# A change to a kernel

A Trainium2 kernel in Tile. Each change is traced through the code before it is run; then its result is given, and at the end why.

## The inputs

From the reference program:

~~~python
kernel_name = 'mk_adj_preln_d1_adj_256_c98efe'
def setup_inputs(seed: int = 0):
    np.random.seed(seed)
    _w = jnp.asarray
    def _rec_inputs():
        import jax
        import jax.numpy as jnp
        _gk = jax.random.key(seed)
        x = 7.22e-05 + 1 * jax.random.normal(jax.random.fold_in(_gk, 1), (32, 512, 256), jnp.float32)
        _w = (1.0 + jnp.arange(512, dtype=jnp.float32)) ** -0.5
        _w = _w / _w.mean()
        _pij = jnp.clip(0.0625 * _w[:, None] * _w[None, :], 0.0, 1.0)
        _a = jax.random.uniform(jax.random.fold_in(_gk, 2), (32, 512, 512)) < _pij
        _a = jnp.logical_or(_a, jnp.swapaxes(_a, -1, -2))
        _a = jnp.logical_or(_a, jnp.eye(512, dtype=bool))
        _af = _a.astype(jnp.float32)
        adj = _af
        return x, adj
    x, adj = _rec_inputs()
    def _L0_gnn_setup():
        import jax, jax.numpy as jnp
        import numpy as np
        from jax import lax
        DIM = 256
        EPS = 1e-05
        def _bn(h, g, b, m, v):
            scale = g / jnp.sqrt(v + EPS)
            return h * scale[None, :, None] + (b - m * scale)[None, :, None]
        def _conv1d(h, w, pad):
            return lax.conv_general_dilated(h, w, window_strides=(1,), padding=[(pad, pad)], dimension_numbers=('NCH', 'OIH', 'NCH'))
        key = jax.random.key(seed)
        ks = jax.random.split(key, 16)
        bs, n, d = (16, 2048, DIM)
        s = 0.05
        return {'x': jax.random.normal(ks[0], (bs, n, d), jnp.float32), 'mask': jnp.ones((bs, n, n), jnp.float32), 'w_se': jax.random.normal(ks[1], (3, d), jnp.float32) * s, 'b_se': jnp.zeros((3,), jnp.float32), 'conv1_w': jax.random.normal(ks[2], (d, d, 1), jnp.float32) * s, 'bn1_g': jnp.ones((d,), jnp.float32), 'bn1_b': jnp.zeros((d,), jnp.float32), 'bn1_m': jnp.zeros((d,), jnp.float32), 'bn1_v': jnp.ones((d,), jnp.float32), 'conv2_w': jax.random.normal(ks[3], (d, d, 17), jnp.float32) * s, 'bn2_g': jnp.ones((d,), jnp.float32), 'bn2_b': jnp.zeros((d,), jnp.float32), 'bn2_m': jnp.zeros((d,), jnp.float32), 'bn2_v': jnp.ones((d,), jnp.float32), 'w_msg': jax.random.normal(ks[4], (d, d), jnp.float32) * s, 'b_msg': jnp.zeros((d,), jnp.float32), 'w_ih': jax.random.normal(ks[5], (3 * d, 2 * d), jnp.float32) * s, 'b_ih': jnp.zeros((3 * d,), jnp.float32), 'w_hh': jax.random.normal(ks[6], (3 * d, d), jnp.float32) * s, 'b_hh': jnp.zeros((3 * d,), jnp.float32)}
    _L0_gnn_all = _L0_gnn_setup()
    _L0_gnn_in = {k: v for k, v in _L0_gnn_all.items() if k in ('w_se', 'b_se', 'conv1_w', 'bn1_g', 'bn1_b', 'bn1_m', 'bn1_v', 'conv2_w', 'bn2_g', 'bn2_b', 'bn2_m', 'bn2_v', 'w_msg', 'b_msg', 'w_ih', 'b_ih', 'w_hh', 'b_hh', )}
    del _L0_gnn_all
    return {
        "x": x,
        "adj": adj,
        "L0_gnn_w_se": _L0_gnn_in["w_se"],
        "L0_gnn_b_se": _L0_gnn_in["b_se"],
        "L0_gnn_conv1_w": _L0_gnn_in["conv1_w"],
        "L0_gnn_bn1_g": _L0_gnn_in["bn1_g"],
        "L0_gnn_bn1_b": _L0_gnn_in["bn1_b"],
        "L0_gnn_bn1_m": _L0_gnn_in["bn1_m"],
        "L0_gnn_bn1_v": _L0_gnn_in["bn1_v"],
        "L0_gnn_conv2_w": _L0_gnn_in["conv2_w"],
        "L0_gnn_bn2_g": _L0_gnn_in["bn2_g"],
        "L0_gnn_bn2_b": _L0_gnn_in["bn2_b"],
        "L0_gnn_bn2_m": _L0_gnn_in["bn2_m"],
        "L0_gnn_bn2_v": _L0_gnn_in["bn2_v"],
        "L0_gnn_w_msg": _L0_gnn_in["w_msg"],
        "L0_gnn_b_msg": _L0_gnn_in["b_msg"],
        "L0_gnn_w_ih": _L0_gnn_in["w_ih"],
        "L0_gnn_b_ih": _L0_gnn_in["b_ih"],
        "L0_gnn_w_hh": _L0_gnn_in["w_hh"],
        "L0_gnn_b_hh": _L0_gnn_in["b_hh"],
    }
~~~

## The kernel

This version passes the check below. Parts that the changes do not touch are left out, as marked.

~~~python
from contextlib import ExitStack
import concourse.bass as bass
import concourse.tile as tile
from concourse import mybir
from concourse.masks import make_identity
from concourse._compat import with_exitstack
F32 = mybir.dt.float32
AF = mybir.ActivationFunctionType
ALU = mybir.AluOpType
PSUM = bass.MemoryType.PSUM
P = 128
EPS = 1e-5
# ... lines 13 to 27 left out
Q = 18
# ... lines 29 to 33 left out
LEAD = 9
# ... lines 35 to 54 left out
):
    nc = tc.nc
    B, N, D = x.shape
    NT = N // P
    ND = D // P
# ... lines 60 to 76 left out
        for k, end in MADE.get(name, {}).items():
# ... lines 78 to 82 left out
        at = 0.0
# ... lines 84 to 89 left out
        at = 0.0
# ... lines 91 to 109 left out
    class Pool:
        def __init__(self, pool, bufs, on_dram=False):
            self.pool, self.bufs, self.on_dram, self.rings = pool, bufs, on_dram, {}
            self.made, self.born = [], 0.0
        def tile(self, shape, dtype, **more):
            t = self.pool.tile(shape, dtype, **more)
            self.made.append(t.tensor.name)
            BORN[t.tensor.name] = self.born
            if self.on_dram:
                ON_DRAM.add(t.tensor.name)
            elif "name" in more:
                ring = self.rings.setdefault(more["name"], [])
                n = more.get("bufs", self.bufs)
                if len(ring) >= n:
                    BORN[t.tensor.name] = released(ring[-n]) + HAND
                ring.append(t.tensor.name)
            return t
        def over(self):
            return max(map(released, self.made)) + HAND
        def free(self, name, bufs=None):
# ... lines 130 to 136 left out
    front = pool_of(ctx, "front", 2)
# ... lines 138 to 145 left out
    def elements(t):
        n = 1
        for k in t.shape[1:]:
            n *= k
        return n
    FLOW, LANES = [], {}
    class Engine:
        def __init__(self, name, engine, fixed, each, tail):
            self.name, self.engine, self.free = name, engine, 0.9
            self.fixed, self.each, self.tail = fixed, each, tail
        def dma_start(self, dst, src, **more):
            run = 4 * min(dst.ap[-1][1], src.ap[-1][1])
            name = "P" if self.name == "POOL" else "H"
            lanes = LANES.setdefault(name, [0.0] * 8)
            at = max(self.free, after("DMA", [dst], [src]), lanes[0])
            if name == "P":
                issue = 1.1 if run < 512 else 0.78 if run == 1024 else 0.55
            else:
                issue = 0.53 if run < 512 else 0.43 if run == 1024 else 0.37
            self.free = at + issue
            rate = 150e3 if run < 512 else 330e3
            flow = (self.free + 1.85, 4 * elements(dst) * dst.shape[0] / rate)
            FLOW.append(flow)
            FLOW.sort()
            del FLOW[:-96]
            end = 0.0
            for arrives, cost in FLOW:
                end = max(end, arrives) + cost
                if (arrives, cost) == flow:
                    break
            lanes.pop(0)
            lanes.append(end)
            note("DMA", [dst], [src], end)
            self.engine.dma_start(dst, src, **more)
            return end
        def __getattr__(self, op):
            def issue(*tiles, **more):
                some = [t for t in tiles if hasattr(t, "ap")]
                given = [v for k, v in more.items() if k in ("bias", "scale") and hasattr(v, "ap")]
                at = max(self.free, after(self.name, some[:1], some[1:] + given))
                wide = some[0].ap[-1][0] > 8 and self.name == "ACT"
                each = self.each * (2.2 if wide else 1.0)
                fixed = 0.13 if op == "memset" else self.fixed
                self.free = at + fixed + each * max(elements(t) for t in some) + 0.1 * len(given)
                note(self.name, some[:1], some[1:] + given, self.free + self.tail)
                getattr(self.engine, op)(*tiles, **more)
            return issue
    dve, act = Engine("DVE", nc.vector, 0.066, 0.00106, 0.085), Engine("ACT", nc.scalar, 0.05, 0.00087, 0.12)
    pool, sp = Engine("POOL", nc.gpsimd, 1.1, 0.0003, 0.0), Engine("SP", nc.sync, 0.0, 0.0, 0.0)
    narrow = False
    def on_pe(out, ins, took):
        nonlocal now
        now = max(now, after("PE", [out], ins)) + took
        note("PE", [out], ins, now + 0.163)
# ... lines 200 to 206 stand in the diff
        nonlocal narrow
        on_pe(ps, [a], 0.11 + 0.1 * narrow)
        narrow = False
        nc.tensor.transpose(ps, a, ident)
    def keep_warm(n):
        nonlocal now
        for _ in range(n):
            now += 0.11
            nc.tensor.transpose(unused[:, :P], ident, ident)
    def matmul_sum(ps, pairs):
        for i, (lhsT, rhs) in enumerate(pairs):
            matmul(ps, lhsT, rhs, start=(i == 0), stop=(i == len(pairs) - 1))
    def bank():
        return gps.tile([P, N], F32, name="ps_g")
    LATER = []
    def later(t, f):
        LATER.append((t, f))
        LATER.sort(key=lambda e: e[0])
    def settle():
        while LATER:
            LATER.pop(0)[1]()
    STORES = []
    def store_at(t, dst, src):
        todo = [lambda: pool.dma_start(dst, src)]
        def run():
            if todo:
                todo.pop()()
        STORES.append(run)
        later(t, run)
    def settle_stores():
        while STORES:
            STORES.pop(0)()
    XS, HT, HB, HR, HR_AT, HG, XN, XR = {}, {}, {}, {}, {}, {}, {}, {}
    NORMS, NORM_AT = {}, {}
    HD = {b: dram.tile([P, ND, N], F32, name=f"hd{b}") for b in range(B)}
    XD_ = {b: dram.tile([N, D], F32, name=f"xd{b}") for b in range(TURNED, B)}
    CD = {b: dram.tile([P, ND, N], F32, name=f"cd{b}") for b in range(B)}
    ND_ = {(b, d): dram.tile([P, N], F32, name=f"nd{b}_{d}") for b in range(B) for d in range(ND)}
    begun = told = 0
    def fetch(b, xs=None):
        if xs is None:
            pool_ = prep if b % 2 and b < TURNED else front
            xs = pool_.tile([P, NT, D], F32, name="x_sb" if pool_ is front else "x_odd", bufs=1)
        XS[b] = xs
        step = NT // 2 if b == 0 else NT
        for c in range(0, NT, step):
# ... lines 253 to 260 left out
    def load_row(b):
        if b not in HR:
            settle_stores()
            HR[b] = front.tile([P, ND, N], F32, name="hT", bufs=2)
            sp.dma_start(HR[b], HD[b])
            HR_AT[b] = done(HR[b])
    def load_graph(b):
        if b < B and b not in HG and begun > b:
            settle_stores()
            HG[b] = front.tile([P, ND, N], F32, name="hTg", bufs=1)
# ... lines 271 to 283 left out
    def residual(b):
        if b not in XC or b in RES or now < max(XC_AT.get(b, 1e9), HB_AT.get(b, 1e9)):
            return
        dve.tensor_tensor(XC[b], XC[b], HB[b], op=ALU.add)
# ... lines 288 to 299 left out
    prep_ctx = ExitStack()
    prep = pool_of(prep_ctx, "prep", 1)
    fetch(0)
    fetch(1)
    vec = const.tile([P, _NCOL], F32, name="vec")
    sp.dma_start(vec, vecs)
    w1 = const.tile([P, ND, D], F32, name="w1")
    sp.dma_start(w1, conv1_w)
    wraw = prep.tile([P, ND, 2, 3, 3, D], F32, name="wraw")
    pool.memset(wraw[:, :, 0, 0, 0, :], 0.0)
    wflat = wraw.rearrange("p i a b c o -> p i (a b c) o")
    wmsg = const.tile([P, ND, D + 3], F32, name="wmsg")
    bmsg = const.tile([P, D + 3], F32, name="bmsg")
    ident = const.tile([P, P], F32, name="ident")
    make_identity(nc, ident)
    mhalf = const.tile([P, 4], F32, name="mhalf")
    pool.memset(mhalf, -0.5)
    def rsqrt(dst, var):
        n = dst.shape[-1]
        t = front.tile([P, 4], F32, name="veps")
        dve.tensor_scalar(t[:, :n], var, EPS, None, op0=ALU.add)
        pool.tensor_tensor(dst, t[:, :n], mhalf[:, :n], op=ALU.pow)
    def bn_affine(name):
        g, bb, m, v = (vec[:, _COL[f"{name}_{k}"] : _COL[f"{name}_{k}"] + ND] for k in "gbmv")
        sc = const.tile([P, ND], F32, name=f"{name}_scale")
        sh = const.tile([P, ND], F32, name=f"{name}_shift")
        rs = front.tile([P, ND], F32, name="bn_rs", bufs=1)
        rsqrt(rs, v)
        dve.tensor_tensor(sc, g, rs, op=ALU.mult)
        t = front.tile([P, ND], F32, name="bn_t", bufs=1)
        dve.tensor_tensor(t, m, sc, op=ALU.mult)
        dve.tensor_tensor(sh, bb, t, op=ALU.subtract)
        return sc, sh
    h1 = const.tile([P, Q * RV], F32, name="h1")
    def input_of(g):
        return h1[:, : Q * sizes(g)[3]].rearrange("p (q i v) -> p q i v", q=Q, i=ND)
    def zeros(g):
        at = input_of(g)
        for b in range(B + 1):
            v = U * b - STARTS[g]
            if 0 <= v <= sizes(g)[0]:
                pool.memset(at[:, : Q if v == sizes(g)[0] else LEAD, :, v : v + 1], 0.0)
                if v > 0:
                    pool.memset(at[:, Q - 1 : Q, :, v - 1 : v], 0.0)
    zeros(0)
# ... lines 345 to 356 stand in the diff
            for k in range(self.asked, min(self.asked + more, NT * B)):
                b, c = k // NT, k % NT
                m = self.masks[b, c] = front.tile([P, N], F32, name="m_sb", bufs=4)
                rows = adj[b].rearrange("(k i) m -> i k m", i=32)
                if b < TURNED:
                    sp.dma_start(m, adj[b, c * P : (c + 1) * P, :])
                for g in range(P // 32 if b >= TURNED else 0):
                    at = c * P + 32 * g
                    sp.dma_start(
                        m[32 * g : 32 * g + 32, :].rearrange("i (k j) -> i k j", j=32),
                        rows[:, :, at : at + 32],
                    )
                self.asked = k + 1
    gr = Graphs()
    def norm(b):
        xs = XS[b]
        st = front.tile([P, NT, 6], F32, name="st")
        mv = front.tile([P, NT, 2], F32, name="mv")
        rstd = front.tile([P, NT], F32, name="rstd")
        shift = front.tile([P, NT], F32, name="shift")
        step = NT // 2 if b == 0 else NT
        for c in range(NT):
            dve.bn_stats(st[:, c, :], xs[:, c, :])
            dve.bn_aggr(mv[:, c, :], st[:, c, :])
            if (c + 1) % step == 0:
                rsqrt(rstd[:, c + 1 - step : c + 1], mv[:, c + 1 - step : c + 1, 1])
            if c % 2:
                yield dve.free + 2.0 if c == NT - 1 else 0.0
        for c0 in range(0, NT, step):
            k = slice(c0, c0 + step)
            dve.scalar_tensor_tensor(
                shift[:, k], mv[:, k, 0], -1.0, rstd[:, k], op0=ALU.mult, op1=ALU.mult
            )
            yield dve.free + 0.2
            for c in range(c0, c0 + step):
                act.activation(
                    xs[:, c, :], xs[:, c, :], AF.Identity if b < TURNED else AF.Relu,
                    bias=shift[:, c : c + 1], scale=rstd[:, c : c + 1],
                )
                if c % 2:
                    yield act.free + LAG
    def norm_some(b):
        if now < NORM_AT[b] or act.free > now + BUSY:
            return False
        NORM_AT[b] = next(NORMS[b], NORM_AT[b])
        if NORMS[b].gi_frame is None:
            del NORMS[b]
        return True
    def norm_t(b, d):
        xn = XS[b]
        if d == 0:
            settle_stores()
            HT[b] = front.tile([P, ND, N], F32, name="hT", bufs=2)
        ps = bank()
        for c in range(NT):
            turn(ps[:, c * P : (c + 1) * P], xn[:, c, d * P : (d + 1) * P])
# ... lines 413 to 416 left out
    def conv1(g, b, o):
        hT = HT[b] if g == 0 else HR[b]
        v0, at = U * b - STARTS[g], input_of(g)
# ... lines 420 to 422 left out
        ps = bank()
# ... lines 424 to 432 left out
        for q, v, k, n in parts:
            src = bass.AP(ps.tensor, ps.offset + n - n0, [ps.ap[0], (1, LEAD), (Q, k)])
            act.activation(
                at[:, q, o, v0 + v : v0 + v + k], src, AF.Relu,
                bias=bn1_sh[:, o : o + 1], scale=bn1_sc[:, o : o + 1],
            )
        if last == U:
            act.activation(
                at[:, LEAD : LEAD + N - Q * full, o, v0 + full], ps[:, Q * full - n0 : n1 - n0],
                AF.Relu, bias=bn1_sh[:, o : o + 1], scale=bn1_sc[:, o : o + 1],
            )
    def fives(src, n, rv, new, again=None):
        flat = src.rearrange("p q e -> p (q e)")
        def get(k, some=n):
            return src[:, k : k + 3 * some - 2 : 3, :]
        def sub(dst, a, b):
            if n == 2 and a > 2:
                dve.tensor_tensor(dst, over(a), get(b) if b < 3 else over(b), op=ALU.subtract)
                return
            some = n if a < 3 else n - 1
            dve.tensor_tensor(dst[:, :some, :], get(a, some), get(b, some), op=ALU.subtract)
            if a > 2:
                at = [src[:, 3 * n - 3 + b, :], flat[:, (b - 3) * rv + 1 : (b - 2) * rv + 1]]
                dve.tensor_tensor(
                    dst[:, some, :], flat[:, (a - 3) * rv + 1 : (a - 2) * rv + 1], at[b > 2],
                    op=ALU.subtract,
                )
        def over(k):
            e = src[:, k, :]
            return bass.AP(e.tensor, e.offset, [e.ap[0], (1 - 3 * rv, 2), (1, rv)])
        def less2(dst, a, b):
            dve.scalar_tensor_tensor(dst, a, -2.0, b, op0=ALU.mult, op1=ALU.add)
        d1 = new()
        sub(d1, 3, 1)
        yield d1
        t = new()
        sub(t, 2, 0)
        yield None
        less2(t, t, d1)
        yield t
        if not again:
            t = new()
        sub(t, 4, 2)
        yield None
        less2(t, d1, t)
        yield t
        f2 = new()
        sub(f2, 3, 2)
        yield None
        t = new()
        sub(t, 2, 1)
        yield None
        less2(t, t, f2)
        yield t
        less2(f2, get(1), f2)
        yield f2
    def fives_alone(src, n, rv, t):
        flat = src.rearrange("p q e -> p (q e)")
        def each(op, ks):
            for m, some in ((slice(0, n - 1), None), (n - 1, flat)):
                def part(k):
                    if k is None:
                        return t[:, m, :]
                    if some is None or k < 3:
# ... lines 497 to 522 stand in the diff
                yield t if k == len(steps) - 1 else None
    def phases(name, n, rv, bufs):
        t = cv.tile([P, n * RV], F32, name=name, bufs=bufs)
        return t[:, : n * rv].rearrange("p (q e) -> p q e", e=rv)
    def x1_of(where, rv):
        t = where.tile([P, 6 * RV], F32, name="x1", bufs=1)
        return t[:, : 6 * rv].rearrange("p (q e) -> p q e", e=rv)
    def operands(g):
        rv = sizes(g)[3]
        h = h1[:, : Q * rv].rearrange("p (q e) -> p q e", q=Q)
        if g == 0:
            more = iter([cv, prep] * 2)
            firsts = fives(h, 6, rv, lambda: x1_of(next(more), rv), again=True)
        else:
            firsts = fives_alone(h, 6, rv, x1_of(cv, rv))
        for x1 in firsts:
            yield None
            if x1 is not None:
                yield from fives(x1, 2, rv, lambda: phases("x2", 2, rv, 6))
    def ends(x2, rv):
        xd = phases("xd", 2, rv, 2)
        d0 = x2[:, 0, :]
        d02 = bass.AP(d0.tensor, d0.offset, [d0.ap[0], (1, 2), (1, rv)])
        dve.tensor_tensor(
            xd, d02, x2[:, 1:2, :].to_broadcast([P, 2, rv]), op=ALU.subtract
        )
        return xd
    WD = [dram.tile([P, 3, ND, D], F32, name=f"wd{n}") for n in range(25)]
    def taps_of(get, new, inplace):
        t = new()
        dve.scalar_tensor_tensor(t, get(1), 2.0, get(0), op0=ALU.mult, op1=ALU.add)
        dve.scalar_tensor_tensor(t, get(2), 4.0, t, op0=ALU.mult, op1=ALU.add)
        yield t
        yield get(0)
        yield get(2)
        t = new()
        dve.tensor_tensor(t, get(0), get(1), op=ALU.subtract)
        dve.tensor_tensor(t, t, get(2), op=ALU.add)
        yield t
        s = t if inplace else new()
        dve.scalar_tensor_tensor(s, get(1), 2.0, t, op0=ALU.mult, op1=ALU.add)
        yield s
    WS, W_AT = [], []
    RING = 6
    PLAIN = 1
    FIRST_FAST = 1
    W_BASE, taken = [], 0
    def new_w():
        nonlocal taken
        taken += 1
        return cv.tile([P, ND, D], F32, name="w", bufs=RING)
    def store_w(dst, src):
        later(act.free + 0.3, lambda: pool.dma_start(dst, src))
    def weights_first():
        outer = [
            taps_of(
                lambda k, i=i: wraw[:, i, :, :, k, :],
                lambda i=i: prep.tile([P, 2, 3, D], F32, name=f"g{i}", bufs=1),
# ... lines 581 to 584 left out
        for j1 in ORDER:
# ... lines 586 to 589 left out
            inner = [
                taps_of(
                    lambda k, i=i: g[i][:, :, k, :],
                    lambda i=i: prep.tile([P, 2, D], F32, name=f"gg{i}", bufs=2),
# ... lines 594 to 597 left out
            for j2 in ORDER:
# ... lines 599 to 605 left out
                for k in range(2):
                    for i in range(ND):
                        act.activation(
                            w[k][:, i, :], gg[i][:, k, :], AF.Copy, scale=GSCALE[j1] * GSCALE[j2]
# ... lines 610 to 626 left out
    def load_weights(done):
        while len(WS) >= 25 and taken < done + RING and next(again, 0) is None:
            pass
    thirds = set()
    def third_weight(m):
        if m in thirds or m % 25 == LONE:
            return
        thirds.add(m)
        w = WS[m]
        dve.tensor_tensor(w[2], w[0], w[1], op=ALU.add)
# ... lines 637 to 642 left out
    def sum_all(to=1e9):
# ... lines 644 to 647 left out
    def summed(g):
# ... lines 649 to 653 left out
        def add(dst, a, b, op=ALU.add):
            SUMS.append((sums_at, lambda: dve.tensor_tensor(dst, a, b, op=op)))
        def onto(f, z, op=ALU.add):
# ... lines 657 to 659 left out
        def more(dst, a, k, b, op=ALU.add):
            SUMS.append((
                sums_at, lambda: dve.scalar_tensor_tensor(dst, a, k, b, op0=ALU.mult, op1=op)
            ))
        def both(dst, ps):
            nonlocal bank_at, sums_at
            if len(ps) == 1:
                act.activation(dst, ps[0], AF.Copy)
            else:
                for k, half in enumerate(ps):
                    n = half.shape[-1]
                    act.activation(dst[:, k * n : (k + 1) * n], half, AF.Copy)
# ... lines 672 to 674 left out
        for j1 in ORDER:
# ... lines 676 to 685 left out
            add(z[:, 0, :], z[:, 0, :], n3)
# ... lines 687 to 695 left out
            add(n2, n1, n2, ALU.subtract)
            more(n1, n1, 2.0, n2, ALU.subtract)
            add(zends, zends, n1[:, None, :].to_broadcast([P, 2, nz]))
            more(z[:, 1, :], n3, 2.0, n2)
            read = summed_to + len(SUMS)
            if j1 == 3:
                def first(z=z):
                    nonlocal y
                    y = cv.tile([P, 9 * NZ], F32, name="y")[:, : 9 * nz].rearrange("p (e f n) -> p e f n", e=3, f=3)
                    for f in range(3):
                        later(dve.free + 0.1, lambda f=f: act.activation(
                            y[:, :, f], z, AF.Copy, scale=float(1 << f)
# ... lines 708 to 711 left out
            else:
                for f in range(3):
                    onto(f, z, ALU.subtract if (f, j1) == (1, 2) else ALU.add)
# ... lines 715 to 721 left out
    def evacuate():
# ... lines 723 to 731 left out
        if g == 0 and b < 2:
# ... lines 733 to 735 left out
            for dst, src in (
                (XC[b][:, o, : Q * full].rearrange("p (u h k) -> p k h u", h=2, k=9), ys[:, :, :, c : c + full]),
                (XC[b][:, o, Q * full :], ys[:, : N - Q * full, 0, c + full]),
            ):
                act.activation(
                    dst, src, AF.Identity, bias=bn2_sh[:, o : o + 1], scale=bn2_sc[:, o : o + 1]
# ... lines 742 to 746 left out
        act.activation(
            part.rearrange("p (u h k) -> p k h u", h=2, k=9),
            ys[:, :, :, c : c + last - first],
            AF.Identity, bias=bn2_sh[:, o : o + 1], scale=bn2_sc[:, o : o + 1],
# ... lines 751 to 772 left out
    def operand_some():
# ... lines 774 to 778 left out
        got = next(xs)
        if got is not None:
# ... lines 781 to 792 left out
    def convolution():
# ... lines 794 to 808 left out
        def hand():
            nonlocal done, in_product
            in_product = False
            if done is not None:
                got, done = done, None
                sums.send(got)
        for g in range(NG):
# ... lines 816 to 824 left out
            for n in range(25):
# ... lines 826 to 831 left out
                if late is None and len(WS) >= 25 and len(X2) >= 25 and begun >= TURNED and prep.over() <= now + 1.0:
# ... lines 833 to 875 left out
                if g > 0:
                    yield lambda: done is None
            hand()
    def late_pools():
# ... lines 880 to 883 left out
        whh = late.tile([P, ND, 3 * D], F32, name="whh")
        wih = late.tile([P, 2 * ND, 3 * D], F32, name="wih")
        sp.dma_start(whh, w_hh)
        sp.dma_start(wih, w_ih)
        wsum = late.tile([P, 3, 3, D], F32, name="wsum")
        tsum = [
            [late.tile([P, n, HALF], F32, name=f"t{k}_{j}") for j, n in enumerate((2, 1, 1))]
            for k in range(3)
        ]
    wih = whh = wsum = tsum = None
    def weight_sums():
        for k, w in enumerate((whh, wih[:, :ND], wih[:, ND:])):
            a11, a12 = w[:, 0, :D], w[:, 1, :D]
            a21, a22 = w[:, 0, D : 2 * D], w[:, 1, D : 2 * D]
            s1, s2, s4 = (wsum[:, k, j, :] for j in range(3))
            dve.tensor_tensor(s1, a21, a22, op=ALU.add)
            dve.tensor_tensor(s2, s1, a11, op=ALU.subtract)
            dve.tensor_tensor(s4, a12, s2, op=ALU.subtract)
            dve.tensor_tensor(a21, a11, a21, op=ALU.subtract)
    OPEN, NEW, NEW_DONE, NEW_B, MIXED = 0, [], [], [FIRST_FAST], [0, 0]
    UPDATED, LEFT = [0, 0], [0]
    T_AT, T_STEP = {}, {}
    sums_free = [FIRST_FAST, FIRST_FAST]
    def data_sums(b):
        for source, steps in enumerate(((0, 1), (2,))):
            step = T_STEP.get((b, source), 0)
            if step == 3 * len(steps) or b >= B - PLAIN:
                continue
            n, k = divmod(step, len(steps))
            k = steps[k]
            if sums_free[n > 1] != b or (HB_AT, RES, XN_AT)[k].get(b, 1e9) > now:
                continue
            t = (HB, XC, XN)[k][b]
            t13, t2, t4 = tsum[k]
            if n == 0:
                dve.tensor_tensor(
                    t13, t[:, :, HALF:], t[:, 0, :].rearrange("p (h n) -> p h n", h=2),
                    op=ALU.subtract,
                )
            elif n == 1:
                dve.tensor_tensor(t2[:, 0], t[:, 1, HALF:], t13[:, 0], op=ALU.subtract)
            else:
                dve.tensor_tensor(t4[:, 0], t[:, 1, :HALF], t2[:, 0], op=ALU.subtract)
            T_STEP[b, source] = step + 1
            if k > 0:
                T_AT[b, n, source] = dve.free + 0.3
# ... lines 930 to 958 stand in the diff
        exp_waits = False
        if not wide:
            extra = acc.tile([P, N], F32, name="ps_acc")
        else:
            extra = pair[1]
        pss = [extra, bank(), bank(), bank()]
        for c in range(NT):
            k = slice(32 * c, 32 * c + 5)
            matmul(
                pss[c], gr.left[k, :], gr.right[k, :], start=True, stop=True,
# ... lines 969 to 975 stand in the diff
        if b < TURNED:
            m, ps = gr.masks.pop((b, c)), bank()
            for k in range(NT):
                turn(ps[:, k * P : (k + 1) * P], m[:, k * P : (k + 1) * P])
            part = at[:, :, c * P : (c + 1) * P]
            dve.tensor_tensor(part, ps.rearrange("p (k n) -> p k n", k=NT), part, op=ALU.mult)
            later(now + 1.0, lambda: gr.ask(1))
            return
        dve.transpose(gr.right, gr.masks.pop((b, c)))
        if c > 0:
            gr.ask(1)
        dve.tensor_tensor(at[:, c, :], gr.right, at[:, c, :], op=ALU.mult)
    def gather(b, msg, at, d):
        ps = bank()
        matmul_sum(ps, [(msg[:, c, d * P : (d + 1) * P], at[:, c, :]) for c in range(NT)])
        sums = gr.right if d == 0 else at[:, 0, :]
        act.activation(sums, ps, AF.Copy)
        store_at(act.free + 0.4, ND_[b, d], sums)
    XB = x.rearrange("b (k i) d -> b i k d", i=32)
    OB = out.rearrange("b (k i) d -> b i k d", i=32)
    def blocks(t, rows, o):
        for g in range(P // 32):
            at = o * P + 32 * g
            sp.dma_start(
                t[32 * g : 32 * g + 32, :].rearrange("i (k j) -> i k j", j=32),
                rows[:, :, at : at + 32],
            )
    def load_res(b, o):
        if (b, o) not in XR:
            XR[b, o] = late.tile([P, Q * U], F32, name="part", bufs=2)[:, :N]
            blocks(XR[b, o], XB[b], o)
    def begin(b):
        nonlocal begun, turning
        if b >= TURNED:
            yield lambda: b not in NORMS
            yield NORM_AT[b]
            xs = XS.pop(b)
            pool.dma_start(XD_[b].rearrange("(c p) d -> p c d", p=P), xs)
            yield done(XD_[b])
            xb = xs.rearrange("p c d -> p (c d)").rearrange("p (o n) -> p o n", o=ND)
            for o in range(ND):
                blocks(xb[:, o, :], XD_[b].rearrange("(k i) d -> i k d", i=32), o)
            yield max(done(xb), front.free("hT", 2))
            settle_stores()
            HT[b] = front.tile([P, ND, N], F32, name="hT", bufs=2)
            turning = True
            for o in range(ND):
                dve.transpose(HT[b][:, o, :], xb[:, o, :])
                if o < ND - 1:
                    yield dve.free
            yield dve.free + 0.4
            pool.dma_start(HD[b], HT[b])
            begun, turning = b + 1, False
            if b + 1 < B:
                later(now + 0.3, lambda: load(b + 1))
            return
        if b == 2:
            yield lambda: told > 0
        yield lambda: b not in NORMS
        yield NORM_AT[b]
        turning = True
        for d in range(ND):
            yield gps.free("ps_g")
            norm_t(b, d)
            if d == ND - 1:
                begun, turning = b + 1, False
                if b < 2 or G <= b < TURNED - 1:
                    load(b + (G if b < 2 else 2))
            yield now
    def rows(g, b):
        nonlocal made, made_at
        for o in range(ND):
            yield gps.free("ps_g")
            conv1(g, b, o)
            if o == ND - 1 and b == batches(g)[-1]:
                made, made_at = g + 1, act.free + LAG
            yield now
        HT.pop(b, None)
    def graph(b):
        nonlocal told, exp_waits
        yield lambda: begun > b
        if b == 0:
            HG[0] = HT[0]
# ... lines 1059 to 1070 stand in the diff
        yield act.free + LAG
        settle_stores()
        at = front.tile([P, NT, N], F32, name="at", bufs=1)
        if in_product:
            exp_waits = True
            yield lambda: not in_product
            yield bank_at
        kernel_exp(at)
        yield act.free + 0.3
        for n in range(NT):
            if (b, n) in gr.masks:
                yield max(done(gr.masks[b, n]), gps.free("ps_g") if b < TURNED else 0.0)
            masked(b, at, n)
            if n < NT - 1:
                yield dve.free - 0.2
        settle()
        yield dve.free + LAG
        for d in range(ND):
            yield gps.free("ps_g")
            gather(b, msg, at, d)
            if d == 0 and b >= TURNED:
                gr.ask(1)
            yield now
    def gates(b):
        nonlocal gating, OPEN
        load_gates(b)
        gating = b
        if b < B - 1:
            sp.dma_start(out[b], x[b])
        else:
            sp.dma_start(out[b][:, :P], x[b][:, :P])
        if not NEW:
            load_sums(b)
        yield HB_AT[b]
        hT = HB[b]
        x_in = []
        def cols(o, g):
            return slice(g * D + o * P, g * D + (o + 1) * P)
        def products(ps, o, g, ks, then=None, of=None, clear=True):
            sources = ((whh, 0), (wih, 0), (wih, ND))
            of = of or ks
            for k in ks:
                w, at = sources[k]
                for i in range(ND):
                    matmul(
# ... lines 1116 to 1119 left out
                if k == ks[-1] and then is not None:
# ... lines 1121 to 1131 left out
        def mix_last(r, z, o, s):
            LEFT[0] += 1
            if is_last(o):
                y = XR[b, o]
                dve.tensor_tensor(z[:, s], z[:, s], r[:, s], op=ALU.mult)
                dve.transpose(r[:, s], z[:, s])
                dve.tensor_tensor(y[:, s], r[:, s], y[:, s], op=ALU.add)
# ... lines 1139 to 1142 left out
            dve.scalar_tensor_tensor(t, z, 1.0, t, op0=ALU.add, op1=ALU.mult)
            dve.scalar_tensor_tensor(r, t, 0.5, r, op0=ALU.mult, op1=ALU.add)
# ... lines 1145 to 1152 left out
        def mix_ahead(z, o):
# ... lines 1154 to 1157 left out
            dve.scalar_tensor_tensor(zh, z, 1.0, hT[:, o, :], op0=ALU.add, op1=ALU.mult)
            dve.tensor_scalar(z, z, -0.5, 0.5, op0=ALU.mult, op1=ALU.add)
            dve.transpose(turned, zh)
            dve.scalar_tensor_tensor(y, turned, 0.5, y, op0=ALU.mult, op1=ALU.add)
        def store(y, o, s):
            for g in range(P // 32):
                at = slice(32 * g, 32 * g + 32)
                dst = OB[b][:, s.start // 32 : s.stop // 32, o * P + 32 * g : o * P + 32 * g + 32]
                src = y[at, s].rearrange("i (k j) -> i k j", j=32)
                if is_last(o):
                    (act if g % 2 else sp).dma_start(dst, src)
                else:
                    pool.dma_start(dst, src, accum_op=ALU.add)
        fast = FIRST_FAST <= b < B - PLAIN
        if b == B - PLAIN:
            for w, at, i in ((whh, w_hh, 0), (wih, w_ih, 0), (wih, w_ih, ND)):
                sp.dma_start(w[:, i, D : 2 * D], at[:, i, D : 2 * D])
# ... lines 1175 to 1195 left out
        def unit(o):
# ... lines 1197 to 1202 left out
            def reset():
                if is_last(o):
                    load_res(b, o)
                if r is None:
                    make_r()
                act.activation(r, ps_r, AF.Tanh, bias=brz[:, o : o + 1], scale=0.5)
                r_made.append(1)
                later(act.free + 0.3, reset_hidden)
            def hidden_half(ps_h, s=slice(0, N)):
                act.activation(
                    ps_h[:, s], ps_h[:, s], AF.Identity, bias=bn[:, o : o + 1], scale=0.5
# ... lines 1214 to 1216 left out
            def reset_hidden():
                nonlocal hidden_at
                while halves and r_made:
                    ps, s = halves.pop(0)
                    dve.scalar_tensor_tensor(
                        ps[:, s], r[:, s], 1.0, ps[:, s], op0=ALU.add, op1=ALU.mult
# ... lines 1223 to 1227 left out
            def update():
# ... lines 1229 to 1233 left out
                act.activation(
                    z, ps_z, AF.Tanh, bias=brz[:, ND + o : ND + o + 1], scale=0.5
# ... lines 1236 to 1241 left out
            if fast:
# ... lines 1243 to 1277 left out
                def spread(ps):
                    dve.tensor_tensor(ps[:, hi], ps_z[:, lo], fifth, op=ALU.add)
# ... lines 1280 to 1322 left out
                if ps_h is None:
# ... lines 1324 to 1360 left out
            if not fast:
# ... lines 1362 to 1371 left out
                if ps_h is None and not is_last(o):
                    ps_h = acc.tile([P, N], F32, name="ps_acc")
                    yield from products(ps_h, o, 2, (0,), lambda: hidden_half(ps_h))
                if ps_h is not None:
# ... lines 1376 to 1414 left out
    def sum_some():
        if not SUMS:
            return False
        if EVAC if SUMS[0][0] is None else SUMS[0][0] > max(now, dve.free) + 0.1:
# ... lines 1419 to 1457 left out
        while dve.free < now + 1.5 and background():
            pass
    def all_graphs():
        for b in range(B):
            yield from graph(b)
    def all_begins():
        for b in range(G, B):
            yield lambda: b in XS and not rows_wait
            yield from begin(b)
    rows_wait = turning = False
    def all_rows():
        nonlocal rows_wait
        for b in range(G):
            yield from begin(b)
            yield act.free + LAG
            yield from rows(0, b)
        for g in range(1, NG):
            for b in batches(g):
                yield lambda: (
                    freed >= g - 1 and begun > b and not turning and at_product >= 25 * g - 4
                )
                if b == batches(g)[0]:
                    zeros(g)
                rows_wait = True
                yield front.free("hT", 2) - 0.5
                load_row(b)
                if b + 1 in batches(g) and b + 1 < begun:
                    later(max(now + 2.5, front.free("hT", 2) - 0.5), lambda b=b: load_row(b + 1))
                yield HR_AT[b]
                yield from rows(g, b)
                del HR[b]
                rows_wait = b + 1 in HR
    def all_gates():
        yield lambda: late is not None
        for b in range(B):
            yield from gates(b)
    streams = {
        "rows": (all_rows(), 1e9, -2.0),
        "begins": (all_begins(), 1.05 * PER, -0.15),
        "graphs": (all_graphs(), 11.5 * PER, -0.5),
        "conv": (convolution(), 80.0, 0.0),
        "gates": (all_gates(), 31.25 * PER, 1.8),
    }
    clock = {name: at for name, (_, _, at) in streams.items()}
    ready = {name: 0.0 for name in streams}
    hold = {name: None for name in streams}
    OTHERS = {
        6: 1, 41: 1, 259: 1, 374: 1, 430: 1, 443: 1, 547: 1, 953: 1, 979: 1, 1020: 2,
        1022: 1, 1182: 1, 1202: 1, 1260: 1, 1291: 1, 1471: 1, 1636: 1, 1670: 1, 1744: 1,
        1745: 1, 1837: 1, 2031: 1, 2149: 1, 2232: 1, 2391: 1, 2604: 1, 2610: 1,
    }
    choices = 0
    unused, waits = acc.tile([P, N], F32, name="ps_acc"), 0
    now = max(5.0, done(ident))
    keep_warm(16)
    load(0)
    while 0 in NORMS:
        NORM_AT[0] = next(NORMS[0], -1.0)
        if NORM_AT[0] < 0.0:
            del NORMS[0]
    bn1_sc, bn1_sh = bn_affine("bn1")
    bn2_sc, bn2_sh = bn_affine("bn2")
    brz = const.tile([P, 2 * ND], F32, name="brz")
    dve.tensor_tensor(
        brz, vec[:, _COL["b_ih"] : _COL["b_ih"] + 2 * ND], vec[:, _COL["b_hh"] : _COL["b_hh"] + 2 * ND],
        op=ALU.add,
    )
    dve.tensor_scalar(brz, brz, 0.5, None, op0=ALU.mult)
    bn = const.tile([P, ND], F32, name="bn")
    dve.tensor_scalar(
        bn, vec[:, _COL["b_hh"] + 2 * ND : _COL["b_hh"] + 3 * ND], 0.5, None, op0=ALU.mult
    )
    NORM_AT[0] = act.free + LAG
    load(1)
    spare = cv.tile([P, 9 * NZ], F32, name="y")
    for b in (2, 3):
        at = (b - 2) * NT * D
        load(b, spare[:, at : at + NT * D].rearrange("p (c d) -> p c d", d=D))
    sp.dma_start(wmsg[:, :, :D], w_msg)
    sp.dma_start(wmsg[:, :, D:], w_se)
    sp.dma_start(bmsg[:, :D], b_msg.to_broadcast([P, D]))
    sp.dma_start(bmsg[:, D:], b_se.rearrange("k o -> o k").to_broadcast([P, 3]))
    for c in range(ND):
        for k0, k1 in ((0, 9), (9, TAPS)):
            sp.dma_start(wflat[:, c, k0 + 1 : k1 + 1, :], conv2_w[:, c, k0:k1, :])
    gr.ask(4)
    while streams:
        names = [k for k in streams if hold[k] is None or hold[k]()]
        able = [k for k in names if ready[k] <= now]
        if not able:
            now += 0.25
            assert now < 1e4
            waits += 1
            if waits % 4 == 3 and not HB:
                keep_warm(1)
            fill()
            continue
# ... lines 1555 to 1559 left out
        got = next(streams[name][0], None)
        if got is None:
# ... lines 1562 to 1568 left out
        elif got is not None:
# ... lines 1570 to 1577 left out
def kernel(**inputs):
# ... lines 1579 to 1585 left out
    sent = {
        "x": given["x"],
        "adj": given["adj"],
        "vecs": _np.concatenate([par[n].reshape(-1, P).T for n, _ in _VECS], axis=1),
# ... lines 1590 to 1610 left out
~~~

## The check

Each version is built for the chip and then run in the instruction-level simulator with its race detector on. The run must end, and the outputs must be finite and agree with the reference within bounds. A version can fail by a data race, a semaphore race, a deadlock, NaN or inf, wrong values, a read of memory that it has not written, or a refusal by the build. The simulator fills memory that was never written with NaN and refuses most reads of bytes that still belong to an earlier tile. Tile gives a tile its slot at its first write; tiles of one tag take their slots in the order in which the code first writes them, while other ready work may be reordered; a deadlock over slots is found when the kernel is built.

## Change 1, to the kernel above

~~~diff
--- before.py
+++ after.py
@@ -200,7 +200,7 @@
     def matmul(ps, lhsT, rhs, **more):
         nonlocal narrow
         few = lhsT.shape[0] < 32
-        on_pe(ps, [lhsT, rhs], (0.2675 if few else max(0.2145, 0.005 + elements(ps) / 600.0)) + 0.1 * (few != narrow))
+        on_pe(ps, [lhsT, rhs], (0.2675 if few else max(0.2235, 0.005 + elements(ps) / 600.0)) + 0.1 * (few != narrow))
         narrow = few
         nc.tensor.matmul(ps, lhsT, rhs, **more)
     def turn(ps, a):
@@ -345,12 +345,8 @@
     class Graphs:
         def __init__(self):
             self.masks, self.asked = {}, 0
-            self.aug = front.tile([P, NT, 5], F32, name="aug", bufs=1)
-            self.augr = front.tile([P, NT, 4, 32], F32, name="augr", bufs=1)
-            self.augl = front.tile([P, NT, 32], F32, name="augl", bufs=1)
-            pool.memset(self.aug, 1.0)
-            pool.memset(self.augr, 0.0)
-            pool.memset(self.augl, -1.0)
+            self.aug = front.tile([P, 5, NT, 32], F32, name="aug", bufs=1)
+            pool.memset(self.aug, -0.5)
             self.left = front.tile([P, P], F32, name="left", bufs=1)
             self.right = front.tile([P, N], F32, name="right", bufs=1)
         def ask(self, more):
@@ -497,26 +493,22 @@
                         return src[:, k : k + 3 * n - 5 : 3, :] if some is None else src[:, 3 * n - 3 + k, :]
                     return flat[:, (k - 3) * rv + 1 : (k - 2) * rv + 1]
                 op(t[:, m, :], *[part(k) for k in ks])
+        def whole(op, ks):
+            op(t, *[t if k is None else src[:, k : k + 3 * n - 2 : 3, :] for k in ks])
         def minus(a, b):
             op = lambda dst, x, y: dve.tensor_tensor(dst, x, y, op=ALU.subtract)
-            if max(k for k in (a, b) if k is not None) > 2:
-                each(op, (a, b))
-            else:
-                whole(op, (a, b))
-        def less2(a, b):
-            op = lambda dst, x, y: dve.scalar_tensor_tensor(dst, x, -2.0, y, op0=ALU.mult, op1=ALU.add)
-            if max(k for k in (a, b) if k is not None) > 2:
-                each(op, (a, b))
-            else:
-                whole(op, (a, b))
-        def whole(op, ks):
-            op(t, *[t if k is None else src[:, k : k + 3 * n - 2 : 3, :] for k in ks])
+            (each if max(k for k in (a, b) if k is not None) > 2 else whole)(op, (a, b))
+        def times(by):
+            op = lambda dst, x, y: dve.scalar_tensor_tensor(dst, x, by, y, op0=ALU.mult, op1=ALU.add)
+            def run(a, b):
+                (each if max(k for k in (a, b) if k is not None) > 2 else whole)(op, (a, b))
+            return run
         for steps in (
             ((minus, 3, 1),),
-            ((minus, 2, 0), (less2, None, 3), (minus, None, 1)),
-            ((minus, 3, 1), (less2, None, 4), (minus, None, 2)),
-            ((minus, 2, 1), (less2, None, 3), (minus, None, 2)),
-            ((minus, 3, 2), (less2, 1, None)),
+            ((times(2.0), 0, None), (times(-2.0), 2, None)),
+            ((times(-2.0), 3, 4), (times(2.0), 1, None), (minus, None, 2)),
+            ((times(-3.0), 2, 3), (times(2.0), 1, None)),
+            ((minus, 3, 2), (times(-2.0), 1, None)),
         ):
             for k, (op, a, b) in enumerate(steps):
                 op(a, b)
@@ -930,29 +922,25 @@
     def messages(b, msg, c):
         ps = bank()[:, : D + 3]
         matmul_sum(ps, [(HG[b][:, i, c * P : (c + 1) * P], wmsg[:, i, :]) for i in range(ND)])
-        dve.tensor_tensor(msg[:, c, :], ps[:, :D], bmsg[:, :D], op=ALU.add)
-        dve.tensor_tensor(gr.aug[:, c, :3], ps[:, D:], bmsg[:, D:], op=ALU.add)
+        dve.tensor_tensor(msg[:, c, :], ps, bmsg, op=ALU.add)
         if c % 2:
-            m = msg[:, c - 1 : c + 1, :]
+            m = msg[:, c - 1 : c + 1, :D]
             later(dve.free + 0.3, lambda: act.activation(m, m, AF.Relu))
-    def factors():
-        aug, augl = gr.aug, gr.augl
+    def factors(msg):
+        aug, s = gr.aug, msg[:, :, D:]
         sq = front.tile([P, NT, 3], F32, name="sq", bufs=1)
-        dve.tensor_tensor(sq, aug[:, :, :3], aug[:, :, :3], op=ALU.mult)
-        dve.tensor_reduce(aug[:, :, 4:5], sq, axis=mybir.AxisListType.X, op=ALU.add)
-        dve.tensor_scalar(augl[:, :, :3], aug[:, :, :3], 2.0, None, op0=ALU.mult)
-        dve.tensor_scalar(augl[:, :, 3:4], aug[:, :, 4:5], -1.0, None, op0=ALU.mult)
-        dve.tensor_copy(
-            gr.augr[:, :, :, :5], aug[:, :, None, :].to_broadcast([P, NT, 4, 5])
-        )
+        dve.tensor_tensor(sq, s, s, op=ALU.mult)
+        dve.tensor_reduce(aug[:, 0, :, 3:4], sq, axis=mybir.AxisListType.X, op=ALU.add)
+        dve.tensor_copy(aug[:, :, :, :3], s[:, None, :, :].to_broadcast([P, 5, NT, 3]))
+        dve.tensor_copy(aug[:, 1:, :, 4:5], aug[:, 0:1, :, 3:4].to_broadcast([P, 4, NT, 1]))
     def factors_t():
         settle_stores()
         ps = bank()
-        turn(ps[:, :P], gr.augl.rearrange("p c k -> p (c k)"))
+        turn(ps[:, :P], gr.aug[:, 0].rearrange("p c k -> p (c k)"))
         act.activation(gr.left, ps[:, :P], AF.Copy)
         ps = bank()
         for c in range(NT):
-            turn(ps[:, c * P : (c + 1) * P], gr.augr[:, c].rearrange("p r k -> p (r k)"))
+            turn(ps[:, c * P : (c + 1) * P], gr.aug[:, 1:, c, :])
         act.activation(gr.right, ps, AF.Copy)
     def kernel_exp(at):
         nonlocal exp_waits
@@ -969,7 +957,7 @@
                 tile_position=(32 * c, 0),
             )
         for c in range(NT):
-            act.activation(at[:, c, :], pss[c], AF.Exp)
+            act.activation(at[:, c, :], pss[c], AF.Exp, scale=2.0)
     def masked(b, at, c):
         if (b, c) not in gr.masks:
             gr.ask(NT * b + c + 1 - gr.asked)
@@ -1059,12 +1047,12 @@
         elif b not in HG:
             load_graph(b)
         yield done(HG[b])
-        msg = front.tile([P, NT, D], F32, name="msg", bufs=1)
+        msg = front.tile([P, NT, D + 3], F32, name="msg", bufs=1)
         for c in range(NT):
             yield gps.free("ps_g")
             messages(b, msg, c)
         told = b + 1
-        factors()
+        factors(msg)
         yield max(dve.free + LAG, gps.free("ps_g"))
         load_graph(b + 1)
         factors_t()
~~~

### Trace

1. The diff, in order.
 - `matmul`: the modelled cost floor goes from 0.2145 to 0.2235. This is host-side arithmetic only, but it shifts `now`.
 - `Graphs.__init__`: tags `aug`, `augr`, `augl` become one `aug` of `[P, 5, NT, 32]`, memset to -0.5.
 - `fives_alone`: `less2` is replaced by `times(by)`, `whole` is moved up, and three of the five step lists are rewritten.
 - `messages`: one DVE add of width D+3 goes into a wider `msg`; the Relu is limited to `:D`.
 - `factors(msg)`: new DVE writes into `aug`.
 - `factors_t`: transposes of `aug` slots 0 and 1..4.
 - `kernel_exp`: `scale=2.0`.
 - `graph`: `msg` becomes `[P, NT, D + 3]`.

2. Sizes. N=512 and D=256, so NT=4 and ND=2. Per partition, old `aug` is 80 bytes, `augr` 2048, `augl` 512, 2640 in all. New `aug` is 5*4*32*4 = 2560. `msg` grows from 4*256*4 = 4096 to 4*259*4 = 4144. The net is 2560+48-2640 = -32 bytes. With padding to 32 bytes, old is 96+2048+512+4096 = 6752 and new is 2560+4160 = 6720. No growth, so space is not a risk.

3. `messages`. `ps = bank()[:, : D + 3]` is 259 fp32, inside one 512-column bank. `dve.tensor_tensor(msg[:, c, :], ps, bmsg, op=ALU.add)` has shapes [P,259] throughout, and one input in PSUM, which the Trainium skill (PSUM page) permits on VectorE. `bmsg` is filled over `:D` and `D:` by two DMAs before the main loop. For c=0..3 the four rows of `msg` are written whole. Relu at c=1 covers rows 0..1, at c=3 rows 2..3, columns `:D`. Would the Relu clip the three embedding columns? No, `m = msg[:, c - 1 : c + 1, :D]` stops before D.

4. Does `gather` still index right? It reads `msg[:, c, d * P : (d + 1) * P]`, columns 0..127 and 128..255, never 256..258. The delayed Relu closures are emitted before the gathers, at the latest by `settle()`, as before.

5. `factors(msg)`, with `s = msg[:, :, D:]` of [P,4,3], row step 259.
 - `sq` = s*s, [P,4,3].
 - `tensor_reduce` to `aug[:, 0, :, 3:4]`, [P,4,1], from [P,4,3]: the same shapes as before.
 - Copy to `aug[:, :, :, :3]`, [P,5,4,3], from `s[:, None, :, :]` broadcast: 3 free dims, the rank of the old `to_broadcast([P, NT, 4, 5])` copy.
 - Copy from `aug[:, 0:1, :, 3:4]` to `aug[:, 1:, :, 4:5]`, [P,4,4,1]. Source is slot 0, field 3; destination is slots 1..4, field 4. No overlap, so a two-port mode cannot spoil it. The source was written by the reduce two instructions earlier, on the same tile; Tile tracks that RAW and emits the semaphore, which the skill (Vector page) names among the things that remove a stale same-engine read.

6. Fields after that. Left (slot 0): (s, |s|², -0.5). Right (slots 1..4): (s, -0.5, |s'|²). Field 4 of slot 0 and field 3 of slots 1..4 keep the memset value, and no later line writes them. The next batch rewrites exactly the other fields, so the constants survive all 32 batches. Product: s·s' - 0.5|s|² - 0.5|s'|². With `scale=2.0` in the Exp this is 2s·s' - |s|² - |s'|². The old product was 2s·s' + (-|s|²)(1) + (-1)|s'|². Equal. Fields 5..31 hold -0.5, finite, and `k = slice(32 * c, 32 * c + 5)` never contracts them.

7. `factors_t`. Left: `gr.aug[:, 0]` is [P,4,32] contiguous, merged to 128 columns; row 32c+k is field k of chunk c. Right: for c=0, `gr.aug[:, 1:, 0, :]` is [P,4,32] with step 128 between replicas; the output row is 32r+k. For c=3 it lands in columns 384..511. `kernel_exp` chunk c takes rows 32c..32c+4 of both, so replica r=c meets chunk c. Right.

8. Is a stepped 3-D operand legal for a PE transpose? It used to be rearranged to 2-D; now the two free dims cannot merge, so the view goes in raw. On hardware, the skill (SBUF page) describes an operand as one start address plus step/count pairs in a 4-D layout, with partitions from dim 0; dims (128,4),(1,32) fit, and the element count is 128. `on_pe(ps, [a], …)` does not look at `a`'s rank. Whether the builder's `transpose` demands rank 2 is not visible; this stays the open access of the diff.

9. `fives_alone`, n=6, writing gk for phase 3m+k. Targets from `fives`: g3-g1; g3-g1-2g2+2g0; g4-g2-2g3+2g1; g3-3g2+2g1; g3-g2-2g1.
 - List 1: g3-g1.
 - List 2: `(times(2.0), 0, None)` gives 2g0 + t, where t is read before this list writes it. Who wrote it? List 1, on the same single `x1` tile. Does anything change it in between? The consumer `fives(x1, 2, …)` writes only into `phases("x2", …)`, so t is still g3-g1. Then -2g2 is added: the target.
 - List 3: -2g3+g4, +2g1, -g2: the target.
 - List 4: -3g2+g3, +2g1: the target.
 - List 5: g3-g2, then -2g1+t: the target.

10. Index check in `each`. (3,4): for m=0..4 part(3) is phases 3,6,9,12,15 and part(4) is 4,7,10,13,16. For m=5 they are `flat[1 : rv+1]` and `flat[rv+1 : 2rv+1]`, as the old steps with 3 and 4 read. (2,3): part(2) is 2,5,8,11,14, then `src[:, 17, :]`. `whole` with k=0 uses phases 0,3,...,15; with k=2 up to 17, below Q=18. `(0, None)` passes through `max` over [0], giving `whole`. Output equal to in1 elementwise at the same addresses is harmless, and VectorE's scalar_tensor_tensor has both inputs starting at partition 0. The closure `by` is bound per call, so there is no late-binding slip.

11. The generator yields fewer Nones: 1,2,3,2,2 against 1,3,3,3,2. Each list still yields `t` exactly once, on its last step, so five x1 forms and 25 x2 forms remain. The consumer's lines are partly left out, but the printed one tests only `if got is not None`.

12. Cost-model shift. 0.2235 and fewer DVE ops move `now`, so streams interleave differently while `OTHERS` keys stay. Data order is still tracked by Tile. Could a tile's slot be taken while an access of its predecessor is emitted later? The printed guards, `settle_stores()` before each `hT`, `hTg` and `at`, and `settle()` before the gathers, are state-based. Some guards for `w`, `x2` and the acc banks stand in left-out lines.

13. Leftover names: `gr.augl`, `gr.augr` appear in no remaining printed line; `factors()` is called once, with its new argument.

14. Weighing: algebra, indices, shapes and space all close. The riskiest new access is the raw `gr.aug[:, 1:, c, :]` into the transpose, closed by the 128-element, two-dim pattern, with a builder rank check as residual doubt. Next comes a slot deadlock from the shifted schedule, with no printed line pointing to one. The forecast is a pass.

Verdict before the run: it passes the check (chance of passing: 82 in 100).

### Result

The version was refused by the build.

~~~text
AssertionError: matmul: the stationary operand (lhsT) lowers to [[640, 128], [128, 4], [1, 32]], which must be a [K, M] pattern with exactly one free dimension (got 3 dims including the partition dim); slice or rearrange lhsT so its free dims merge (the compiler back end: "RHS AP can only have one free dimension")
  line 1450, in all_graphs: yield from graph(b)
  line 1058, in graph: factors_t()
  line 943, in factors_t: turn(ps[:, c * P : (c + 1) * P], gr.aug[:, 1:, c, :])
  line 210, in turn: nc.tensor.transpose(ps, a, ident)
~~~

## Trying a fix

Step 8 of the trace left this open: `gr.aug[:, 1:, c, :]` reaches `nc.tensor.transpose` as [[640, 128], [128, 4], [1, 32]], two free dims where the build takes one. The repair lays each chunk's four replicas side by side, leaving slot 0 as is; other printed `turn` operands merge.

~~~diff
--- before.py
+++ after.py
@@ -932,6 +932,7 @@
         dve.tensor_tensor(sq, s, s, op=ALU.mult)
         dve.tensor_reduce(aug[:, 0, :, 3:4], sq, axis=mybir.AxisListType.X, op=ALU.add)
-        dve.tensor_copy(aug[:, :, :, :3], s[:, None, :, :].to_broadcast([P, 5, NT, 3]))
-        dve.tensor_copy(aug[:, 1:, :, 4:5], aug[:, 0:1, :, 3:4].to_broadcast([P, 4, NT, 1]))
+        dve.tensor_copy(aug[:, 0, :, :3], s)
+        dve.tensor_copy(aug[:, 1:, :, :3], s[:, :, None, :].to_broadcast([P, NT, 4, 3]))
+        dve.tensor_copy(aug[:, 1:, :, 4], aug[:, 0, :, 3:4].to_broadcast([P, NT, 4]))
     def factors_t():
         settle_stores()
@@ -941,5 +942,5 @@
         ps = bank()
         for c in range(NT):
-            turn(ps[:, c * P : (c + 1) * P], gr.aug[:, 1:, c, :])
+            turn(ps[:, c * P : (c + 1) * P], gr.aug[:, 1 + c].rearrange("p r k -> p (r k)"))
         act.activation(gr.right, ps, AF.Copy)
     def kernel_exp(at):
~~~

Slot 1 + c now holds chunk c, with replica r at step 32, so each transpose reads 128 adjacent columns, as slot 0 already does. Row 32r+k and column block c keep their meaning, and the constants stay at -0.5. The tile keeps its 2560 bytes. One more DVE copy per graph shifts the modelled clock; a slot deadlock or a later fault hidden by this build stop is the remaining risk, judged smaller than the evidence for a pass. Chance of passing: 83 in 100.

The patched version passed the check.

The patched version builds and agrees with the reference in the simulator; it was not run on a chip. The patch cures the fault: each right-hand operand now merges into one free dimension. It gives up the single copy that wrote `s` into all five slots, for one more DVE copy. It relies on NT and the replica count both being 4. No run tested the rewritten copies apart from the new `turn` line.

## Why change 1 failed

The deciding rule comes from the message: the stationary operand has a partition dimension and exactly one free dimension. Two free dimensions longer than one merge only if the outer step equals the inner count times the inner step. Before the change, `augr` was `[P, NT, 4, 32]`, so fixing the chunk left the four replicas adjacent, and `rearrange("p r k -> p (r k)")` flattened them.

On a chip. The build refuses this version, so no program exists and nothing reaches a chip.

The trace in hindsight. Step 8 rightly saw that "the two free dims cannot merge, so the view goes in raw", and it left open whether the builder demands rank 2. Its evidence, "dims (128,4),(1,32) fit" a 4-D layout and an element count of 128, concerns operands in general and does not show what a stationary operand may be. Step 14 went wrong: it said that the shapes close and called the access closed by the same pattern, while still naming a builder rank check as residual doubt. Step 11's counts are all the yields of `fives_alone`; one in each list is `t`, not None, and nothing turns on it.

The printed code gave a warning: the removed lines flattened both operands with `rearrange("p c k -> p (c k)")` and `rearrange("p r k -> p (r k)")`, and only the left one kept that form. The other printed `turn` calls take plain slices with one free dimension.

Steps 12 and 14 raised a possible slot deadlock. The patched version does not have it, and the refused build stopped before it could show one.

To carry over. When a tile's layout changes under a TensorE matmul or transpose, write out the step/count pairs of the stationary operand, which is `lhsT` in a matmul and the data in a transpose. Outside the fp8 DoubleRow modes, the build requires one free dimension after merging, so where two free dimensions longer than one remain, the outer step must equal the inner count times the inner step. A fitting element count is not enough.
